# A change to a kernel

A Trainium2 kernel in raw Bass. Each change is traced through the code before it is run; then its result is given, and at the end why.

## The inputs

From the reference program:

~~~python
kernel_name = 'mk_flamingo_gated_d4_seqx_r8_30cc56'
~~~

The reference program's inputs, by name, type and shape:

~~~text
x: float32 [16, 64, 128]
ctx_1024: float32 [16, 64, 128]
fside_Bx16xSxS2_0: float32 [16, 16, 64, 64]
fside_SxS2_0: float32 [64, 64]
mask_BxS2_bf0: bool [16, 64]
mask_BxS_bf1: bool [16, 64]
g_xattn: float32 [4]
g_ffn: float32 [4]
L0_xattn_Wq: float32 [128, 128]
L0_xattn_bq: float32 [128]
L0_xattn_Wk: float32 [128, 128]
L0_xattn_bk: float32 [128]
L0_xattn_Wv: float32 [128, 128]
L0_xattn_bv: float32 [128]
L0_xattn_Wo: float32 [128, 128]
L0_xattn_bo: float32 [128]
L0_ffn_shared_up: float32 [512, 128]
L0_ffn_shared_gate: float32 [512, 128]
L0_ffn_shared_down: float32 [128, 512]
L0_ffn_routed_up: float32 [7, 512, 128]
L0_ffn_routed_gate: float32 [7, 512, 128]
L0_ffn_routed_down: float32 [7, 128, 512]
L0_ffn_router_w: float32 [7, 128]
L1_xattn_Wq: float32 [128, 128]
L1_xattn_bq: float32 [128]
L1_xattn_Wk: float32 [128, 128]
L1_xattn_bk: float32 [128]
L1_xattn_Wv: float32 [128, 128]
L1_xattn_bv: float32 [128]
L1_xattn_Wo: float32 [128, 128]
L1_xattn_bo: float32 [128]
L1_ffn_gate_w: float32 [16, 128]
L1_ffn_expert_bias: float32 [16]
L1_ffn_w1: float32 [16, 64, 128]
L1_ffn_b1: float32 [16, 64]
L1_ffn_w2: float32 [16, 128, 64]
L1_ffn_b2: float32 [16, 128]
L1_ffn_w3: float32 [16, 64, 128]
L1_ffn_b3: float32 [16, 64]
L1_ffn_sw1: float32 [128, 128]
L1_ffn_sb1: float32 [128]
L1_ffn_sw2: float32 [128, 128]
L1_ffn_sb2: float32 [128]
L1_ffn_sw3: float32 [128, 128]
L1_ffn_sb3: float32 [128]
L2_xattn_W_q: float32 [128, 128]
L2_xattn_b_q: float32 [128]
L2_xattn_W_k: float32 [128, 128]
L2_xattn_b_k: float32 [128]
L2_xattn_W_v: float32 [128, 128]
L2_xattn_b_v: float32 [128]
L2_xattn_W_o: float32 [128, 128]
L2_xattn_b_o: float32 [128]
L2_ffn_gate_w: float32 [16, 128]
L2_ffn_gate_b: float32 [16]
L2_ffn_We1: float32 [16, 128, 64]
L2_ffn_be1: float32 [16, 64]
L2_ffn_We2: float32 [16, 64, 128]
L2_ffn_be2: float32 [16, 128]
L2_ffn_We3: float32 [16, 128, 64]
L2_ffn_be3: float32 [16, 64]
L2_ffn_ws1: float32 [128, 128]
L2_ffn_bs1: float32 [128]
L2_ffn_ws2: float32 [128, 128]
L2_ffn_bs2: float32 [128]
L2_ffn_ws3: float32 [128, 128]
L2_ffn_bs3: float32 [128]
L3_xattn_W_q: float32 [128, 128]
L3_xattn_W_k: float32 [128, 128]
L3_xattn_W_v: float32 [128, 128]
L3_xattn_W_o: float32 [128, 128]
L3_ffn_W_router: float32 [8, 128]
L3_ffn_b_router: float32 [8]
L3_ffn_experts_inter: float32 [8, 128, 512]
L3_ffn_experts_out: float32 [8, 512, 128]
~~~

## The kernel

This version passes the check below. Parts that the changes do not touch are left out, as marked.

~~~python
from contextlib import ExitStack
import concourse.bass as bass
from concourse import mybir
ALU = mybir.AluOpType
ACT = mybir.ActivationFunctionType
AX_X = mybir.AxisListType.X
F32 = mybir.dt.float32
F16 = mybir.dt.float16
U8 = mybir.dt.uint8
P = 128
B, S, D = 16, 64, 128
HEADS, HD = 16, 8
LAYERS = 4
TILES = B * S // P
HALF = 512
HP = HEADS // 2
SCALE = HD ** -0.5
EPS = 1e-5
NEG = -1e30
CAPACITY = 160
EXPERTS = [7, 16, 16, 8]
ROUTER_AT = [0, 7, 23, 39]
CHUNKS = [32, 9, 9, 32]
PER_EXPERT = [4, 9, 9, 4]
MATS = [3, 3, 3, 2]
UNITS = [2 * c for c in CHUNKS]
UNIT_AT = [sum(UNITS[:l]) for l in range(LAYERS + 1)]
FFN_COLS = [CHUNKS[l] * MATS[l] * P for l in range(LAYERS)]
GRAIN = 768
AW_COLS = 14 * P
AW_FIRST = 5 * P
COMB = 17
SUMS = [16, 2, 2, 16]
TURN_AT = [2, 1, 1, 3]
NEXT_AT = [62, 12, 12]
KV_AT = 24
SPREAD = [(0, 2), (2, 5), (5, 8)]
COMB_TURN_AT = 8
COUNT_AT = 12
ROUTER_FIRST = 6
SUM_AT = [sum(SUMS[:l]) for l in range(LAYERS + 1)]
GRAINS = []
for _l in range(LAYERS):
    for _c in range(0, FFN_COLS[_l], GRAIN):
        GRAINS.append((_l, _c, min(GRAIN, FFN_COLS[_l] - _c)))
GRAIN_AT = [next(n for n, g in enumerate(GRAINS) if g[0] == l) for l in range(LAYERS)]
SPLIT_AT = [[range(2 * p, 2 * p + 2) for p in range(TILES)],
            [range(GRAIN_AT[1] + p, min(GRAIN_AT[1] + p + 1, GRAIN_AT[2])) for p in range(TILES)],
            [range(GRAIN_AT[2] + 2 * p, min(GRAIN_AT[2] + 2 * p + 2, len(GRAINS))) for p in range(TILES)],
            [range(0)] * TILES]
assert [n for layer in SPLIT_AT for r in layer for n in r] == list(range(len(GRAINS)))
def unit(l, u):
    if l in (0, 3):
        k = PER_EXPERT[l]
        e, t, place = u // (2 * k), u // k % 2, u % k
        return k * e + place, t, e, place
    if u < 2:
        return 0, u, 0, 0
    k = CHUNKS[l] - 1
    return 1 + (u - 2) % k, (u - 2) // k, 0, 1 + (u - 2) % k
def once(l, t=0):
    return (1, 2 + t, 4 + t, 6)[l]
def mat(l, m):
    return m if l == 0 else 2 + 3 * l + m
def bc_last(ap, n):
    return ap.unsqueeze(len(ap.shape)).broadcast_to(list(ap.shape) + [n])
def bc_mid(ap, n):
    return ap.unsqueeze(1).broadcast_to([ap.shape[0], n, ap.shape[1]])
def build(nc, a):
    ctx = ExitStack()
    with ctx:
        def sb(name, shape, dt=F32):
            return ctx.enter_context(nc.sbuf_tensor(name, shape, dt))
        def sem(name):
            return ctx.enter_context(nc.semaphore(name))
        bank = [ctx.enter_context(nc.psum_tensor(f"bank{i}", [P, 512], F32)) for i in range(8)]
        X = sb("X", [P, TILES, D])
        XN = sb("XN", [P, TILES // 2, D])
        xT = sb("xT", [P, 2, B * S], F16)
        QZ = sb("QZ", [P, 2, 2, B * S], F16)
        KT = sb("KT", [P, 2, B * S], F16)
        KM = sb("KM", [P, 2, HD, B * S], F16)
        VH = sb("VH", [P, B, HP, 2, HD + 1], F16)
        VL = sb("VL", [P, B, HP, 2, HD + 1], F16)
        CT = sb("CT", [P, 2, B, 2, S], F16)
        AW = sb("AW", [P, 2, 14, P], F16)
        WA = sb("WA", [P, 2, FFN_COLS[0]], F16)
        WB = sb("WB", [P, 2, FFN_COLS[1]], F16)
        stage = sb("stage", [P, 2, GRAIN])
        CB = sb("CB", [P, TILES, HALF])
        work = sb("work", [P, 4096])
        ident = sb("ident", [P, P])
        before = sb("before", [P, P], F16)
        ones16 = sb("ones16", [P, P], F16)
        ones8 = sb("ones8", [P, TILES])
        expo = sb("expo", [P, TILES])
        cols = sb("cols", [P, 50])
        rope = sb("rope", [P, 2, S])
        BO = sb("BO", [P, LAYERS, D])
        TG = sb("TG", [P, 8])
        RW = sb("RW", [P, 2, 47], F16)
        rw32 = sb("rw32", [P, 47])
        RB = sb("RB", [P, 40])
        SXS = sb("SXS", [P, S])
        base = sb("base", [P, TILES, S])
        pad8 = sb("pad8", [P, TILES, S], U8)
        qm8 = sb("qm8", [P, TILES], U8)
        QM = sb("QM", [P, TILES])
        B2 = sb("B2", [COMB, 2, D])
        REV = sb("REV", [P, HEADS])
        bn = sb("bn", [P, TILES, 6])
        mv = sb("mv", [P, TILES, 2])
        veps = sb("veps", [P, TILES])
        rstd = sb("rstd", [P, TILES])
        top = sb("top", [P, 2, HEADS])
        rden = sb("rden", [P, 2, HEADS])
        ON = [sb(f"ON{i}", [P, D]) for i in range(2)]
        OT = sb("OT", [P, P])
        WO = sb("WO", [P, LAYERS, P])
        rt = [sb(f"rt{i}", [P, TILES * 16]) for i in range(8)]
        rs = [sb(f"rs{i}", [P, 32]) for i in range(8)]
        mask16 = sb("mask16", [P, TILES * 8], F16)
        spare = sb("spare", [P, 1])
        comb = sb("comb", [P, TILES * COMB])
        combT = sb("combT", [COMB, B * S])
        BIAS = CB[:, 0:4, :].rearrange("p (i a) (h k) -> p i (a h) k", a=2, k=S)
        prob = [work[:, 0:1024], work[:, 1024:2048]]
        PT = [[work[:, at:at + 512].bitcast(F16) for at in (lo, lo + 512)] for lo in (2048, 3072)]
        gated = [work[:, 0:512], work[:, 512:1024]]
        h32 = [work[:, 1024:1536], work[:, 1536:2048]]
        hh = work[:, 2048:3072].bitcast(F16).rearrange("p (s n) -> p s n", s=4)
        hl = work[:, 3072:4096].bitcast(F16).rearrange("p (s n) -> p s n", s=4)
        raw = WB[:, :, :].rearrange("p a n -> p (a n)").bitcast(F32)
        comb_dram = nc.dram_tensor("comb_scratch", [2, COMB, B * S], F32, kind="Internal").ap()
        names = """first_in consts_in rw_in aw0_in aw_in ctx_in x_in fside_in0 fside_in1 stage_in0 stage_in1 km_in km_zero
        comb_out comb_in0 comb_in1 comb_in2 out_done
        ident_made consts_made tanh_made table_used q_zero aw_hi aw_lo ctx_hi ctx_lo rw_hi rw_lo
        dve_step pool_step split_hi split_lo bias_ready
        var_ready rstd_ready xn_ready xn_turned xh_ready xl_ready
        k_proj k_rot k_hi k_lo v_proj v_hi v_lo q_proj q_rot q_hi q_lo
        scores maxima shifted shifted_last probs pt_turned pt_hi pt_lo pv o_norm o_turned ot_ready y_done x_attn
        logits copied exp_in exp_out counts_in counts comb_ready comb_turned combT_ready
        gate_done up_done silu_done h32_done hh_done hl_done down_done sum_done sum_read x_out""".split()
        s = {n: sem(n) for n in names}
        def aw(i, hl):
            return AW[:, hl, i, :]
        def weight(l, chunk, m, hl):
            at = (chunk * MATS[l] + m) * P
            return (WA if l in (0, 3) else WB)[:, hl, at:at + P]
        def grain_of(l, chunk):
            return GRAIN_AT[l] + ((chunk + 1) * MATS[l] * P - 1) // GRAIN + 1
        def turn_bank(n, t):
            return bank[0 if n % 2 and t == 0 else 6 + t]
        def acc_bank(l, e, t):
            return bank[4 + t + (2 * (e % 2) if l == 3 else 0)]
        CONTEXT = [("k", 0), ("k", 1), ("v", 0), ("v", 1), ("v", 2), ("v", 3)]
        def context_bank(l, i):
            return bank[((0, 1, 2, 3, 4, 5), (6, 7) * 3, (4, 5, 7, 6, 4, 5), (4, 5, 7, 6, 4, 5))[l][i]]
        def context_frees(l, i):
            return None if l == 0 or i < 2 or (l > 1 and i < 4) else CONTEXT[i - 2 if l == 1 else i - 4]
        def context_at(l, u):
            if l == 0:
                return [u - KV_AT] if KV_AT <= u < KV_AT + len(CONTEXT) else []
            return range(2, len(CONTEXT)) if l < 3 and u == 1 else []
        def query_bank(l, t):
            return bank[t] if l == 0 else bank[4 + 3 * t]
        block = ctx.enter_context(nc.Block())
        @block.sync
        def _(sp):
            sp.dma_start(X[:, :, :], a["x"].rearrange("(t p) d -> p t d", p=P)).then_inc(s["x_in"], 16)
            sp.dma_start(raw[:, 0:AW_FIRST], a["attn_w"][:, 0:AW_FIRST]).then_inc(s["aw0_in"], 16)
            sp.dma_start(raw[:, AW_COLS:AW_COLS + B * S], a["ctxT"]).then_inc(s["ctx_in"], 16)
            for dst, src in ((cols[:, :], a["cols"]), (rope[:, :, :], a["rope"]),
                             (TG[:, :], a["gates"].partition_broadcast(P))):
                sp.dma_start(dst, src).then_inc(s["first_in"], 16)
            sp.dma_start(raw[:, AW_FIRST:AW_COLS], a["attn_w"][:, AW_FIRST:AW_COLS]).then_inc(s["aw_in"], 16)
            sp.dma_start(rw32[:, :], a["router_w"]).then_inc(s["rw_in"], 16)
            for dst, src in (
                (BO[:, :, :], a["bo"].partition_broadcast(P)),
                (RB[:, :], a["router_b"].partition_broadcast(P)), (SXS[:, :], a["sxs"]),
                (pad8[0:S, :, :], a["pad"][0].partition_broadcast(S)),
                (pad8[S:P, :, :], a["pad"][1].partition_broadcast(S)),
                (qm8[:, :], a["qmask"]), (B2[:, :, :], a["b2"]), (WO[:, :, :], a["wo"]),
            ):
                sp.dma_start(dst, src).then_inc(s["consts_in"], 16)
            def load_grain(n):
                l, c, w = GRAINS[n]
                if n >= 2:
                    sp.wait_ge(s["split_lo"], n - 1)
                sp.dma_start(stage[:, n % 2, 0:w], a[f"ffn_w{l}"][:, c:c + w]).then_inc(s[f"stage_in{n % 2}"], 16)
            def place_keys(l):
                sp.wait_ge(s["k_lo"], 2 * l + 2)
                if l == 0:
                    sp.wait_ge(s["km_zero"], 2)
                else:
                    sp.wait_ge(s["scores"], TILES * l)
                for j in range(HD):
                    for r in (0, S):
                        lo = r + HD * j
                        sp.dma_start(KM[lo:lo + HD, :, j, :], KT[lo:lo + HD, :, :]).then_inc(s["km_in"], 16)
            def load_fside(p):
                if p >= 2:
                    sp.wait_ge(s["shifted"], TILES + p - 1)
                sp.dma_start(BIAS[:, p % 2, :, :].rearrange("p h k -> p (h k)"),
                             a["fside"][p]).then_inc(s[f"fside_in{p % 2}"], 16)
            def spread_comb(l, t):
                half = slice(HALF * t, HALF * t + HALF)
                sp.wait_ge(s["combT_ready"], 2 * (l - 1) + t + 1)
                sp.dma_start(comb_dram[l - 1, :, half], combT[:, half]).then_inc(s["comb_out"], 16)
                sp.wait_ge(s["comb_out"], 16 * (2 * (l - 1) + t + 1))
                for g, (lo, hi) in enumerate(SPREAD):
                    if t:
                        sp.wait_ge(s["h32_done"], UNIT_AT[l] + 2 + hi)
                    for e in range(2):
                        rows = comb_dram[l - 1, 1:COMB, half].rearrange("(j e) n -> e j n", e=2)[e, lo:hi]
                        sp.dma_start(CB[S * e:S * e + S, lo:hi, :], rows.partition_broadcast(S)
                                     ).then_inc(s[f"comb_in{g}"], 16)
            for n in range(2):
                load_grain(n)
            place_keys(0)
            for n in range(2, GRAIN_AT[1]):
                load_grain(n)
            load_fside(0)
            load_fside(1)
            place_keys(1)
            for n in range(GRAIN_AT[1], GRAIN_AT[1] + 2):
                load_grain(n)
            for p in range(2, TILES):
                load_fside(p)
                if GRAIN_AT[1] + p < GRAIN_AT[2] + 2:
                    load_grain(GRAIN_AT[1] + p)
            spread_comb(1, 0)
            place_keys(2)
            spread_comb(1, 1)
            for n in range(GRAIN_AT[2] + 2, len(GRAINS)):
                load_grain(n)
            spread_comb(2, 0)
            place_keys(3)
            spread_comb(2, 1)
            for t in range(2):
                sp.wait_ge(s["sum_read"], SUM_AT[4] - 1 + t)
                sp.dma_start(a["out"].rearrange("(t p) d -> p t d", p=P)[:, 4 * t:4 * t + 4, :],
                             X[:, 4 * t:4 * t + 4, :]).then_inc(s["out_done"], 16)
            sp.wait_ge(s["out_done"], 32)
        @block.gpsimd
        def _(pool):
            steps = [0]
            def step(ins):
                steps[0] += 1
                ins.then_inc(s["pool_step"], 1)
            def settle():
                pool.wait_ge(s["pool_step"], steps[0])
            def link(ins):
                step(ins)
                settle()
            link(pool.memset(ident[:, :], 0.0))
            link(pool.memset(before[:, :], 1.0))
            link(pool.memset(expo[:, :], -0.5))
            pool.affine_select(out=ident[:, :], in_=ident[:, :], compare_op=ALU.not_equal, fill=1.0, base=0,
                               pattern=[[-1, P]], channel_multiplier=1).then_inc(s["ident_made"], 1)
            pool.wait_ge(s["ident_made"], 1)
            def powers(n, t):
                pool.wait_ge(s["var_ready"], 2 * n + t + 1)
                pool.tensor_tensor(rstd[:, 4 * t:4 * t + 4], veps[:, 4 * t:4 * t + 4],
                                   expo[:, 4 * t:4 * t + 4], ALU.pow).then_inc(s["rstd_ready"], 1)
                pool.wait_ge(s["rstd_ready"], 2 * n + t + 1)
            powers(0, 0)
            powers(0, 1)
            pool.memset(QZ[:, :, :, :].rearrange("p r h n -> p (r h n)").bitcast(F32), 0.0).then_inc(s["q_zero"], 1)
            pool.wait_ge(s["q_zero"], 1)
            for hl_ in range(2):
                pool.memset(KM[:, hl_, :, :].rearrange("p j n -> p (j n)").bitcast(F32), 0.0
                            ).then_inc(s["km_zero"], 1)
                pool.wait_ge(s["km_zero"], hl_ + 1)
            for v in (VH, VL):
                link(pool.memset(v[:, :, :, :, :].rearrange("p b h e d -> p (b h e d)"), 0.0))
            for e in range(2):
                link(pool.memset(VH[S * e:S * e + S, :, :, e, HD], 1.0))
            link(pool.affine_select(out=before[:, :], in_=before[:, :], compare_op=ALU.is_gt, fill=0.0, base=0,
                                    pattern=[[1, P]], channel_multiplier=-1))
            link(pool.memset(ones16[:, :], 1.0))
            link(pool.memset(ones8[:, :], 1.0))
            for j in range(HEADS):
                link(pool.memset(REV[:, j:j + 1], float(HEADS - j)))
            pool.memset(REV[:, 0:1], float(HEADS)).then_inc(s["consts_made"], 1)
            pool.wait_ge(s["consts_made"], 1)
            def low_grain(n):
                l, c, w = GRAINS[n]
                dst = WA if l in (0, 3) else WB
                pool.wait_ge(s["split_hi"], n + 1)
                pool.tensor_tensor(dst[:, 1, c:c + w], stage[:, n % 2, 0:w], dst[:, 0, c:c + w],
                                   ALU.subtract).then_inc(s["split_lo"], 1)
                pool.wait_ge(s["split_lo"], n + 1)
            def low_halves(l):
                at = UNIT_AT[l]
                for u in range(UNITS[l]):
                    pool.wait_ge(s["hh_done"], at + u + 1)
                    if u >= 4:
                        pool.wait_ge(s["down_done"], at + u - 3)
                    pool.tensor_tensor(hl[:, u % 4, :], h32[u % 2], hh[:, u % 4, :], ALU.subtract
                                       ).then_inc(s["hl_done"], 1)
                    pool.wait_ge(s["hl_done"], at + u + 1)
                    if u == NEXT_AT[l]:
                        powers(2 * l + 2, 0)
            def shift(p):
                pool.wait_ge(s["maxima"], p + 1)
                dst = prob[p % 2][:, HALF:2 * HALF].rearrange("p (h k) -> p h k", h=HD)
                pool.tensor_tensor(dst, dst, bc_last(top[:, p % 2, HD:2 * HD], S), ALU.subtract
                                   ).then_inc(s["shifted_last"], 1)
                pool.wait_ge(s["shifted_last"], p + 1)
            def add_bias(p):
                pool.wait_ge(s[f"fside_in{p % 2}"], 16 * (p // 2 + 1))
                if p == 0:
                    pool.wait_ge(s["copied"], 1)
                if p >= 2:
                    pool.wait_ge(s["shifted"], TILES + p - 1)
                pool.tensor_tensor(BIAS[:, p % 2, :, :], BIAS[:, p % 2, :, :], bc_mid(base[:, p, :], HEADS),
                                   ALU.add).then_inc(s["bias_ready"], 1)
                pool.wait_ge(s["bias_ready"], p + 1)
            for l in range(LAYERS):
                if l == 1:
                    powers(2 * l, 0)
                if l:
                    powers(2 * l, 1)
                for p in range(TILES):
                    if l == 1 and p == 0:
                        add_bias(0)
                    if l == 1:
                        shift(p)
                    if l == 1 and p + 1 < TILES:
                        add_bias(p + 1)
                    if p == TILES - 1:
                        powers(2 * l + 1, 0)
                    for n in SPLIT_AT[l][p]:
                        low_grain(n)
                powers(2 * l + 1, 1)
                if l in (1, 2):
                    low_halves(l)
        @block.scalar
        def _(act):
            def split_weights(lo, hi, arrived):
                act.wait_ge(s[arrived], 16)
                act.activation(AW[:, 0, lo:hi, :].rearrange("p i n -> p (i n)"), raw[:, P * lo:P * hi], ACT.Copy
                               ).then_inc(s["aw_hi"], 1)
            def keys(l, t):
                dst = KT[:, 0, HALF * t:HALF * t + HALF]
                if t == 0 and l:
                    act.wait_ge(s["km_in"], 256 * l)
                if l == 0:
                    act.wait_ge(s["k_rot"], t + 1)
                    act.activation(dst, work[:, HALF * t:HALF * t + HALF], ACT.Copy).then_inc(s["k_hi"], 1)
                else:
                    act.wait_ge(s["k_proj"], 2 * l + t + 1)
                    act.activation(dst, context_bank(l, t)[:, :], ACT.Identity, bias=cols[:, 3 * l + 1:3 * l + 2]
                                   ).then_inc(s["k_hi"], 1)
            def values(l, j):
                if l == 0:
                    act.wait_ge(s["consts_made"], 1)
                else:
                    act.wait_ge(s["pv"], TILES * l)
                act.wait_ge(s["v_proj"], 4 * l + j + 1)
                for e in range(2):
                    rows = slice(S * e, S * e + S)
                    src = context_bank(l, 2 + j)[rows, :].rearrange("p (b h e d) -> p (b h) e d", b=4, h=HP, e=2)
                    dst = VH[rows, 4 * j:4 * j + 4, :, e, 0:HD].rearrange("p b h d -> p (b h) d")
                    ins = act.activation(dst, src[:, :, e, :], ACT.Copy)
                ins.then_inc(s["v_hi"], 1)
            def context(l, i):
                kind, part = CONTEXT[i]
                (keys if kind == "k" else values)(l, part)
            tables = [0]
            def load_table(kind):
                if tables[0]:
                    act.wait_ge(s["table_used"], tables[0])
                else:
                    act.wait_ge(s["consts_made"], 1)
                act.activation(spare[:, :], ones8[:, 0:1], kind).then_inc(s["table_used"], 1)
                tables[0] += 1
            def turned(n, t):
                act.wait_ge(s["xn_turned"], 2 * n + t + 1)
                act.activation(xT[:, 0, HALF * t:HALF * t + HALF], turn_bank(n, t)[:, :], ACT.Copy
                               ).then_inc(s["xh_ready"], 1)
            def queries(l, t):
                if l == 0:
                    act.wait_ge(s["q_zero"], 1)
                    act.wait_ge(s["q_rot"], t + 1)
                else:
                    act.wait_ge(s["q_proj"], 2 * l + t + 1)
                    if t == 0:
                        act.wait_ge(s["scores"], TILES * l)
                for r in range(2):
                    rows = slice(S * r, S * r + S)
                    dst = QZ[rows, r, 0, HALF * t:HALF * t + HALF]
                    if l == 0:
                        ins = act.activation(dst, work[rows, HALF * t:HALF * t + HALF], ACT.Copy)
                    else:
                        ins = act.activation(dst, query_bank(l, t)[rows, :], ACT.Identity, bias=cols[rows, 3 * l:3 * l + 1])
                ins.then_inc(s["q_hi"], 1)
            def high_grain(n):
                l, c, w = GRAINS[n]
                act.wait_ge(s[f"stage_in{n % 2}"], 16 * (n // 2 + 1))
                if n == GRAIN_AT[1]:
                    act.wait_ge(s["aw_lo"], 2)
                    act.wait_ge(s["ctx_lo"], 2)
                if n == GRAIN_AT[2]:
                    act.wait_ge(s["down_done"], UNIT_AT[2])
                if n == GRAIN_AT[3]:
                    act.wait_ge(s["down_done"], UNIT_AT[1])
                act.activation((WA if l in (0, 3) else WB)[:, 0, c:c + w], stage[:, n % 2, 0:w], ACT.Copy
                               ).then_inc(s["split_hi"], 1)
            def attention(l):
                exp_scale = 2.0 if l == 1 else SCALE
                for k in range(TILES + 4):
                    if 1 <= k <= TILES:
                        i = TILES * l + k - 1
                        for g in range(2):
                            act.wait_ge(s["pt_turned"], 2 * i + g + 1)
                            if i >= 2:
                                act.wait_ge(s["pv"], i - 1)
                            act.activation(PT[i % 2][0][:, HALF * g:HALF * g + HALF], bank[4 + g][:, :], ACT.Copy
                                           ).then_inc(s["pt_hi"], 1)
                    if l and k == 1:
                        turned(2 * l, 1)
                    if l and k == 2:
                        queries(l, 1)
                    if 3 <= k < TILES + 3:
                        i = TILES * l + k - 3
                        act.wait_ge(s["o_turned"], i + 1)
                        act.wait_ge(s["y_done"], i)
                        act.activation(OT[:, :], bank[7][:, 0:P], ACT.Identity, bias=cols[:, 3 * l + 2:3 * l + 3]
                                       ).then_inc(s["ot_ready"], 1)
                    if k < TILES:
                        i = TILES * l + k
                        act.wait_ge(s["shifted"], i + 1)
                        if l == 1:
                            act.wait_ge(s["shifted_last"], k + 1)
                        act.activation(prob[k % 2], prob[k % 2], ACT.Exp, scale=exp_scale).then_inc(s["probs"], 1)
                    if k < TILES:
                        for n in SPLIT_AT[l][k]:
                            high_grain(n)
                    if k == TILES:
                        turned(2 * l + 1, 0)
                    if l in (1, 2) and k == TILES + 2:
                        exponent(l, 0)
                    if l == 0 and k == TILES + 1:
                        load_table(ACT.Silu)
            def exponent(l, t=0):
                n = EXPERTS[l] * TILES // (2 if l in (1, 2) else 1)
                act.wait_ge(s["exp_in"], once(l, t))
                act.activation(rt[1][:, 0:n], rt[1][:, 0:n], ACT.Exp, scale=-1.0 if l == 1 else 1.0
                               ).then_inc(s["exp_out"], 1)
            def spread(l, t):
                act.wait_ge(s["comb_turned"], 2 * (l - 1) + t + 1)
                if l == 2:
                    act.wait_ge(s["sum_done"], 1 + t)
                    act.wait_ge(s["comb_out"], 16 * (1 + t))
                act.activation(combT[:, HALF * t:HALF * t + HALF], bank[6][0:COMB, :], ACT.Copy
                               ).then_inc(s["combT_ready"], 1)
            def ffn(l):
                at = UNIT_AT[l]
                if l in (1, 2):
                    turned(2 * l + 1, 1)
                    context(l + 1, 0)
                    context(l + 1, 1)
                    spread(l, 0)
                    exponent(l, 1)
                for u in range(UNITS[l] + 1):
                    if l == 3 and u < UNITS[l]:
                        act.wait_ge(s["gate_done"], at + u + 1)
                        if u >= 4:
                            act.wait_ge(s["down_done"], at + u - 3)
                        act.activation(hh[:, u % 4, :], bank[u % 4][:, :], ACT.Relu).then_inc(s["hh_done"], 1)
                    if l < 3 and u < UNITS[l]:
                        c = unit(l, u)[0]
                        act.wait_ge(s["gate_done"], at + u + 1)
                        if u >= 2:
                            act.wait_ge(s["h32_done"], at + u - 1)
                        kind = {"bias": cols[:, 12 + 18 * (l - 1) + c:13 + 18 * (l - 1) + c]} if l else {}
                        act.activation(gated[u % 2], bank[u % 2][:, :], ACT.Silu, **kind).then_inc(s["silu_done"], 1)
                    if l < 3 and u >= 1:
                        v = u - 1
                        act.wait_ge(s["h32_done"], at + v + 1)
                        if v >= 4:
                            act.wait_ge(s["down_done"], at + v - 3)
                        act.activation(hh[:, v % 4, :], h32[v % 2], ACT.Copy).then_inc(s["hh_done"], 1)
                    for i in context_at(l, u):
                        context(l + 1, i)
                    if l in (0, 3) and u == TURN_AT[l]:
                        turned(2 * l + 1, 1)
                    if l in (0, 3) and u == ROUTER_FIRST:
                        exponent(l)
                    if l in (1, 2) and u == COMB_TURN_AT:
                        spread(l, 1)
                    if l in (1, 2) and u == NEXT_AT[l] + 2:
                        turned(2 * l + 2, 0)
                    if l in (1, 2) and u == NEXT_AT[l] + 4:
                        queries(l + 1, 0)
            split_weights(0, 5, "aw0_in")
            act.wait_ge(s["ctx_in"], 16)
            ctx32 = raw[:, AW_COLS:AW_COLS + B * S].rearrange("p (b k) -> p b k", b=B)
            for e in range(2):
                act.activation(CT[:, 0, :, e, :], ctx32, ACT.Copy).then_inc(s["ctx_hi"], 1)
            turned(0, 0)
            turned(0, 1)
            act.wait_ge(s["first_in"], 48)
            act.activation(TG[:, :], TG[:, :], ACT.Tanh).then_inc(s["tanh_made"], 1)
            for i in range(len(CONTEXT)):
                context(0, i)
            queries(0, 0)
            queries(0, 1)
            split_weights(5, 14, "aw_in")
            act.wait_ge(s["rw_in"], 16)
            act.activation(RW[:, 0, :], rw32[:, :], ACT.Copy).then_inc(s["rw_hi"], 1)
            for l in range(LAYERS):
                if l == 1:
                    turned(2 * l, 0)
                    queries(l, 0)
                load_table(ACT.Exp)
                attention(l)
                ffn(l)
        @block.tensor
        def _(pe):
            def three(out, lhsT, rhs, start=True, stop=True):
                pe.matmul(out, lhsT(0), rhs(0), start=start, stop=False, skip_group_check=True)
                pe.matmul(out, lhsT(1), rhs(0), start=False, stop=False, skip_group_check=True)
                return pe.matmul(out, lhsT(0), rhs(1), start=False, stop=stop, skip_group_check=True)
            def project(out, w, src, t):
                return three(out, lambda h: aw(w, h), lambda h: src(h)[:, HALF * t:HALF * t + HALF] if src else
                             CT[:, h, 8 * t:8 * t + 8, 0, :])
            def keys(l, t):
                mm = project(context_bank(l, t)[:, :].rearrange("p (b k) -> p b k", b=8), mat(l, 1), None, t)
                if l == 0:
                    mm = project(bank[6 + t][:, :].rearrange("p (b k) -> p b k", b=8), mat(0, 4), None, t)
                mm.then_inc(s["k_proj"], 1)
            def values(l, j):
                for b in range(4):
                    mm = three(context_bank(l, 2 + j)[:, P * b:P * b + P],
                               lambda h: CT[:, h, 4 * j + b, :, :].rearrange("p e k -> p (e k)"),
                               lambda h: aw(mat(l, 2), h), start=(b == 0))
                mm.then_inc(s["v_proj"], 1)
            def context(l, i):
                kind, part = CONTEXT[i]
                if l == 0 and i == 0:
                    pe.wait_ge(s["aw_lo"], 1)
                    pe.wait_ge(s["ctx_lo"], 2)
                    pe.wait_ge(s["xl_ready"], 2)
                if l and i == 0:
                    pe.wait_ge(s["aw_lo"], 2)
                    pe.wait_ge(s["pt_lo"], 2 * TILES * l)
                if i == (0 if l == 1 else 2) and l:
                    pe.wait_ge(s["exp_in"], once(l - 1, 1))
                    if l > 1:
                        pe.wait_ge(s["combT_ready"], 2 * (l - 2) + 1)
                if context_frees(l, i):
                    last, at = context_frees(l, i)
                    pe.wait_ge(s[f"{last}_lo"], (2 if last == "k" else 4) * l + at + 1)
                (keys if kind == "k" else values)(l, part)
            def turn_normed(n, t):
                if n == 0 and t == 0:
                    pe.wait_ge(s["ident_made"], 1)
                if n and n % 2 == 0 and t == 0:
                    pe.wait_ge(s["v_lo"], 2 * n + 4)
                pe.wait_ge(s["xn_ready"], 2 * n + t + 1)
                for q in range(4):
                    mm = pe.transpose(turn_bank(n, t)[:, P * q:P * q + P], XN[:, q, :], ident[:, :])
                mm.then_inc(s["xn_turned"], 1)
            def xn_split(n, t):
                pe.wait_ge(s["xh_ready"], 2 * n + t + 1)
                pe.wait_ge(s["xl_ready"], 2 * n + t + 1)
            def queries(l, t):
                xn_split(2 * l, t)
                if l == 0:
                    pe.wait_ge(s["k_rot"], t + 1)
                    pe.wait_ge(s["v_lo"], t + 1)
                mm = project(query_bank(l, t)[:, :], mat(l, 0), lambda h: xT[:, h, :], t)
                if l == 0:
                    mm = project(bank[2 + t][:, :], mat(0, 3), lambda h: xT[:, h, :], t)
                mm.then_inc(s["q_proj"], 1)
            def take_scores(l, p):
                i = TILES * l + p
                if p == 0:
                    pe.wait_ge(s["km_in"], 256 * (l + 1))
                if p % 4 == 0:
                    pe.wait_ge(s["q_hi"], 2 * l + p // 4 + 1)
                    pe.wait_ge(s["q_lo"], 2 * l + p // 4 + 1)
                if p >= 2:
                    pe.wait_ge(s["shifted"], i - 1)
                for ha, hb in ((0, 0), (1, 0), (0, 1)):
                    for r in range(2):
                        for b in range(2):
                            tok = slice(P * p + S * b, P * p + S * b + S)
                            mm = pe.matmul(bank[2 * (p % 2) + r][S * b:S * b + S, :].rearrange("p (j k) -> p j k", j=HD),
                                           QZ[:, r, ha, tok], KM[:, hb, :, tok],
                                           start=(ha == 0 and hb == 0), stop=(hb == 1))
                mm.then_inc(s["scores"], 1)
            def turn_probs(l, p):
                i = TILES * l + p
                pe.wait_ge(s["probs"], i + 1)
                for g in range(2):
                    if i >= 1:
                        pe.wait_ge(s["pt_lo"], 2 * i - 1 + g)
                    for q in range(4):
                        at = (4 * g + q) * P
                        mm = pe.transpose(bank[4 + g][:, P * q:P * q + P], prob[p % 2][:, at:at + P], ident[:, :])
                    mm.then_inc(s["pt_turned"], 1)
            def weigh_values(l, p):
                i = TILES * l + p
                if p == 0:
                    pe.wait_ge(s["v_lo"], 4 * (l + 1))
                if i == 0:
                    pe.wait_ge(s["consts_made"], 1)
# ... lines 612 to 625 left out
            def turn_out(l, p):
                i = TILES * l + p
                pe.wait_ge(s["o_norm"], i + 1)
                if i >= 1:
                    pe.wait_ge(s["x_attn"], i)
                if p == 0:
                    pe.wait_ge(s["q_lo"], 2 * l + 2)
                pe.transpose(bank[7][:, 0:P], ON[p % 2][:, :], ident[:, :]).then_inc(s["o_turned"], 1)
            def project_out(l, p):
                i = TILES * l + p
                if i == 0:
                    pe.wait_ge(s["consts_in"], 16 * 8)
                pe.wait_ge(s["ot_ready"], i + 1)
                pe.matmul(bank[7][:, P:2 * P], OT[:, :], WO[:, l, :], start=True, stop=True,
                          skip_group_check=True).then_inc(s["y_done"], 1)
            def attention(l):
                take_scores(l, 0)
                for k in range(TILES + 3):
                    if 1 <= k <= TILES:
                        turn_probs(l, k - 1)
                    if 3 <= k < TILES + 3:
                        turn_out(l, k - 3)
                    if l and k == 1:
                        turn_normed(2 * l, 1)
                    if l and k == 2:
                        queries(l, 1)
                    if l in (1, 2) and k == TILES + 2:
                        logits(l, 0)
                    if k + 1 < TILES:
                        take_scores(l, k + 1)
                    if 2 <= k < TILES + 2:
                        weigh_values(l, k - 2)
                    if k == TILES:
                        pe.wait_ge(s["shifted"], TILES * (l + 1))
                        turn_normed(2 * l + 1, 0)
                    if 3 <= k < TILES + 3:
                        project_out(l, k - 3)
                    if k == TILES + (1 if l in (0, 3) else 2):
                        slice_in(l, 0)
            def slice_in(l, u):
                at = UNIT_AT[l]
                c, t = unit(l, u)[0:2]
                xn_split(2 * l + 1, t)
                pe.wait_ge(s["split_lo"], grain_of(l, c))
                rhs = lambda h: xT[:, h, HALF * t:HALF * t + HALF]
                if l == 3:
# ... lines 672 to 681 left out
            def logits(l, t=0):
                experts = EXPERTS[l]
                halves = l in (1, 2)
                xn_split(2 * l + 1, t if halves else 1)
                if l == 0:
                    pe.wait_ge(s["rw_lo"], 1)
                for q in range(TILES // 2 if halves else TILES):
                    tile = (4 * t + q) * P
                    mm = three(bank[1 if halves and t == 0 else 7][:, experts * q:experts * q + experts],
                               lambda h: xT[:, h, tile:tile + P],
                               lambda h: RW[:, h, ROUTER_AT[l]:ROUTER_AT[l] + experts], start=(q == 0))
                mm.then_inc(s["logits"], 1)
            def ffn(l):
                at = UNIT_AT[l]
                def second_half():
                    pe.wait_ge(s["x_attn"], TILES * (l + 1))
                    turn_normed(2 * l + 1, 1)
# ... lines 699 to 724 left out
                def turn_comb(t):
                    pe.wait_ge(s["comb_ready"], once(l, t))
                    if t == 0:
                        pe.wait_ge(s["o_norm"], TILES * (l + 1))
                    else:
                        pe.wait_ge(s["combT_ready"], 2 * (l - 1) + 1)
                        if l < 3:
                            pe.wait_ge(s["v_lo"], 4 * (l + 2))
                    for q in range(4):
                        at_ = COMB * (4 * t + q)
                        mm = pe.transpose(bank[6][0:COMB, P * q:P * q + P], comb[:, at_:at_ + COMB], ident[:, :])
                    mm.then_inc(s["comb_turned"], 1)
                def count():
                    pe.wait_ge(s["counts_in"], 1)
                    pe.wait_ge(s["consts_made"], 1)
                    pe.matmul(bank[7][:, 0:64], before[:, :], mask16[:, :], start=True, stop=False,
                              skip_group_check=True)
                    for q in range(TILES - 1):
                        mm = pe.matmul(bank[7][:, 8 * q + 8:64].rearrange("p (t e) -> p t e", e=8), ones16[:, :],
                                       bc_mid(mask16[:, 8 * q:8 * q + 8], TILES - 1 - q),
                                       start=False, stop=(q == TILES - 2), skip_group_check=True)
                    mm.then_inc(s["counts"], 1)
# ... lines 747 to 774 left out
            turn_normed(0, 1)
            for i in range(len(CONTEXT)):
                context(0, i)
            for l in range(LAYERS):
# ... lines 779 to 785 left out
        def _(dve):
            steps = [0]
            def step(ins):
                steps[0] += 1
                ins.then_inc(s["dve_step"], 1)
            def settle():
                dve.wait_ge(s["dve_step"], steps[0])
            def link(ins):
                step(ins)
                settle()
            tt, ts, stt = dve.tensor_tensor, dve.tensor_scalar, dve.scalar_tensor_tensor
            def split_weights(lo, hi, n):
                dve.wait_ge(s["aw_hi"], n)
                tt(AW[:, 1, lo:hi, :].rearrange("p i n -> p (i n)"), raw[:, P * lo:P * hi],
                   AW[:, 0, lo:hi, :].rearrange("p i n -> p (i n)"), ALU.subtract).then_inc(s["aw_lo"], 1)
            def split_context():
                dve.wait_ge(s["ctx_hi"], 2)
                ctx32 = raw[:, AW_COLS:AW_COLS + B * S].rearrange("p (b k) -> p b k", b=B)
                for e in range(2):
                    tt(CT[:, 1, :, e, :], ctx32, CT[:, 0, :, e, :], ALU.subtract).then_inc(s["ctx_lo"], 1)
            def prepare():
                dve.wait_ge(s["rw_hi"], 1)
                tt(RW[:, 1, :], rw32[:, :], RW[:, 0, :], ALU.subtract).then_inc(s["rw_lo"], 1)
                dve.wait_ge(s["consts_in"], 16 * 8)
                step(dve.tensor_copy(QM[:, :], qm8[:, :]))
                link(ts(base[:, :, :], pad8[:, :, :], NEG, None, ALU.mult))
                stt(base[:, :, :], bc_mid(SXS[:, :], TILES), 0.5, base[:, :, :], ALU.mult, ALU.add
                    ).then_inc(s["copied"], 1)
            def rotate(l, sem_in, count, even, swap, b0, b1, done, t):
                dve.wait_ge(s[sem_in], count)
                ra = work[:, HALF * t:HALF * t + HALF].rearrange("p (b k) -> p b k", b=8)
                rb = work[:, 1024 + HALF * t:1024 + HALF * t + HALF].rearrange("p (b k) -> p b k", b=8)
                step(stt(ra, even[:, :].rearrange("p (b k) -> p b k", b=8), cols[:, b0:b0 + 1],
                         bc_mid(rope[:, 0, :], 8), ALU.add, ALU.mult))
                link(stt(rb, swap[:, :].rearrange("p (b k) -> p b k", b=8), cols[:, b1:b1 + 1],
                         bc_mid(rope[:, 1, :], 8), ALU.add, ALU.mult))
                tt(ra, ra, rb, ALU.add).then_inc(s[done], 1)
            def keys(l, t):
                dve.wait_ge(s["k_hi"], 2 * l + t + 1)
                half = slice(HALF * t, HALF * t + HALF)
                if l == 0:
                    tt(KT[:, 1, half], work[:, half], KT[:, 0, half], ALU.subtract).then_inc(s["k_lo"], 1)
                else:
                    stt(KT[:, 1, half], context_bank(l, t)[:, :], cols[:, 3 * l + 1:3 * l + 2], KT[:, 0, half],
                        ALU.add, ALU.subtract).then_inc(s["k_lo"], 1)
            def values(l, j):
                dve.wait_ge(s["v_hi"], 4 * l + j + 1)
                for e in range(2):
                    rows = slice(S * e, S * e + S)
                    src = context_bank(l, 2 + j)[rows, :].rearrange("p (b h e d) -> p (b h) e d", b=4, h=HP, e=2)
                    hi, lo = (v[rows, 4 * j:4 * j + 4, :, e, 0:HD].rearrange("p b h d -> p (b h) d")
                              for v in (VH, VL))
                    ins = tt(lo, src[:, :, e, :], hi, ALU.subtract)
                ins.then_inc(s["v_lo"], 1)
            def context(l, i):
                kind, part = CONTEXT[i]
                (keys if kind == "k" else values)(l, part)
# ... lines 843 to 856 left out
            def normalise_tokens(n, t):
                dve.wait_ge(s["rstd_ready"], 2 * n + t + 1)
                if n or t:
                    dve.wait_ge(s["xn_turned"], 2 * n + t)
                for q in range(4):
                    tile = 4 * t + q
                    ins = ts(XN[:, q, :], X[:, tile, :], mv[:, tile, 0:1], rstd[:, tile:tile + 1],
                             ALU.subtract, ALU.mult)
                ins.then_inc(s["xn_ready"], 1)
            def turned(n, t):
                dve.wait_ge(s["xh_ready"], 2 * n + t + 1)
                half = slice(HALF * t, HALF * t + HALF)
                tt(xT[:, 1, half], turn_bank(n, t)[:, :], xT[:, 0, half], ALU.subtract).then_inc(s["xl_ready"], 1)
            def queries(l, t):
                dve.wait_ge(s["q_hi"], 2 * l + t + 1)
                for r in range(2):
                    rows = slice(S * r, S * r + S)
                    half = slice(HALF * t, HALF * t + HALF)
                    if l == 0:
                        ins = tt(QZ[rows, r, 1, half], work[rows, half], QZ[rows, r, 0, half], ALU.subtract)
                    else:
                        ins = stt(QZ[rows, r, 1, half], query_bank(l, t)[rows, :], cols[rows, 3 * l:3 * l + 1],
                                  QZ[rows, r, 0, half], ALU.add, ALU.subtract)
                ins.then_inc(s["q_lo"], 1)
            def attention(l):
                outputs = bank[6][:, 0:HEADS * (HD + 1)].rearrange("p (h d) -> p h d", h=HEADS)
                def shift(p, before_last):
# ... lines 884 to 892 left out
                    seen = []
                    for ps, dst, heads in pairs:
                        if l == 3:
                            ins = ts(dst, ps, 50.0 / SCALE, -50.0 / SCALE, ALU.min, ALU.max)
                        elif l == 1:
                            step(stt(dst, ps, SCALE / 2, BIAS[:, p % 2, heads, :], ALU.mult, ALU.add))
                        else:
                            step(dve.tensor_reduce(top[:, p % 2, heads], ps, AX_X, ALU.max))
# ... lines 901 to 910 left out
                    elif l != 3:
                        for (ps, dst, heads), n in zip(pairs, seen):
                            dve.wait_ge(s["dve_step"], n)
                            ins = tt(dst, ps, bc_last(top[:, p % 2, heads], S), ALU.subtract)
                    ins.then_inc(s["shifted"], 1)
                def invert_sums(p):
                    dve.wait_ge(s["pv"], TILES * l + p + 1)
                    step(dve.reciprocal(rden[:, p % 2, :], outputs[:, :, HD]))
                def normalise(p):
                    i = TILES * l + p
                    settle()
                    if l == 3:
                        link(ts(rden[:, p % 2, :], rden[:, p % 2, :], QM[:, p:p + 1], None, ALU.mult))
                    if i >= 2:
                        dve.wait_ge(s["o_turned"], i - 1)
                    tt(ON[p % 2][:, :].rearrange("p (h d) -> p h d", h=HEADS), outputs[:, :, 0:HD],
                       bc_last(rden[:, p % 2, :], HD), ALU.mult).then_inc(s["o_norm"], 1)
                def add_out(p):
                    i = TILES * l + p
                    dve.wait_ge(s["y_done"], i + 1)
                    stt(X[:, p, :], bank[7][:, P:2 * P], TG[:, l:l + 1], X[:, p, :], ALU.mult, ALU.add
                        ).then_inc(s["x_attn"], 1)
                def first_stats(p):
                    dve.wait_ge(s["x_attn"], TILES * l + p + 1)
                    step(dve.bn_stats(bn[:, p, :], X[:, p, :]))
                def last_stats(p):
                    settle()
                    step(dve.bn_aggr(mv[:, p, :], bn[:, p, :]))
# ... lines 939 to 980 left out
            def router(l, part, t=0):
                G = TILES // 2 if l in (1, 2) else TILES
# ... lines 983 to 985 left out
                T = [r[:, 0:n] for r in rt]
                def first_max(src, sel, small, small2, tmp, groups, width):
                    sm, sm2 = small[:, 0:groups], small2[:, 0:groups]
                    link(dve.tensor_reduce(sm, v3(src, groups), AX_X, ALU.max))
                    link(tt(v3(sel, groups), v3(src, groups), bc_last(sm, width), ALU.is_equal))
                    link(tt(v3(tmp, groups), v3(sel, groups), bc_mid(REV[:, HEADS - width:HEADS], groups), ALU.mult))
                    link(dve.tensor_reduce(sm2, v3(tmp, groups), AX_X, ALU.max))
                    link(tt(v3(sel, groups), v3(tmp, groups), bc_last(sm2, width), ALU.is_equal))
                def largest(src, groups, width):
                    w = groups * width
                    first_max(src, T[3][:, 0:w], rs[0], rs[1], T[4][:, 0:w], groups, width)
                    link(stt(T[5][:, 0:w], T[3][:, 0:w], NEG, src, ALU.mult, ALU.add))
                def second(groups, width):
                    w = groups * width
                    first_max(T[5][:, 0:w], T[6][:, 0:w], rs[2], rs[1], T[4][:, 0:w], groups, width)
                    link(tt(T[3][:, 0:w], T[3][:, 0:w], T[6][:, 0:w], ALU.add))
# ... lines 1002 to 1071 left out
            def ffn(l):
# ... lines 1073 to 1093 left out
                def rest(u):
                    dve.wait_ge(s["hh_done"], at + u + 1)
                    if u >= 4:
                        dve.wait_ge(s["down_done"], at + u - 3)
                    if l == 3:
                        stt(hl[:, u % 4, :], bank[u % 4][:, :], 0.0, hh[:, u % 4, :], ALU.max, ALU.subtract
                            ).then_inc(s["hl_done"], 1)
                    else:
                        tt(hl[:, u % 4, :], h32[u % 2], hh[:, u % 4, :], ALU.subtract).then_inc(s["hl_done"], 1)
# ... lines 1103 to 1123 left out
                for u in range(UNITS[l] + 3):
# ... lines 1125 to 1164 left out
                    elif u > ROUTER_FIRST + 8:
                        sums(u - 3)
            dve.wait_ge(s["x_in"], 16)
            variance(0, 0, True)
            variance(0, 1, True)
# ... lines 1170 to 1174 left out
            turned(0, 1)
            dve.wait_ge(s["first_in"], 48)
            for t in range(2):
                rotate(0, "k_proj", t + 1, bank[t], bank[6 + t], 1, 49, "k_rot", t)
            for i in range(len(CONTEXT)):
                context(0, i)
            for t in range(2):
# ... lines 1182 to 1193 left out
def kernel(**inputs):
# ... lines 1195 to 1217 left out
    rope = np.stack([np.tile(np.cos(angle), (HEADS, 1)), np.tile(np.sin(angle) * sign, (HEADS, 1))], 1)
    def slices(*ms):
        return np.stack(ms, 2).reshape(P, -1)
    def wide(m):
        return m.reshape(P, -1, P)
    def tall(m):
        return m.reshape(-1, P, P).transpose(1, 0, 2)
    def hidden(first, rest, flip):
        parts = ([first] if first is not None else []) + list(rest)
        return [p.T for p in parts] if flip else parts
# ... lines 1228 to 1262 left out
    aps = {k: nc.dram_tensor(f"in_{k}", x.shape, mybir.dt.from_np(x.dtype), kind="ExternalInput").ap()
           for k, x in arrays.items()}
    aps["out"] = nc.dram_tensor("out_x", (B * S, D), F32, kind="ExternalOutput").ap()
# ... lines 1266 to 1269 left out
~~~

## The check

Each version is built for the chip and then run in the instruction-level simulator with its race detector on. The run must end, and the outputs must be finite and agree with the reference within bounds. A version can fail by a data race, a semaphore race, a deadlock, NaN or inf, wrong values, a read of memory that it has not written, or a refusal by the build. The simulator fills memory that was never written with NaN and refuses most reads of bytes that still belong to an earlier tile.

## Change 1, to the kernel above

~~~diff
--- before.py
+++ after.py
@@ -27,6 +27,7 @@
 UNIT_AT = [sum(UNITS[:l]) for l in range(LAYERS + 1)]
 FFN_COLS = [CHUNKS[l] * MATS[l] * P for l in range(LAYERS)]
 GRAIN = 768
+STAGES = 4
 AW_COLS = 14 * P
 AW_FIRST = 5 * P
 COMB = 17
@@ -86,7 +87,7 @@
         AW = sb("AW", [P, 2, 14, P], F16)
         WA = sb("WA", [P, 2, FFN_COLS[0]], F16)
         WB = sb("WB", [P, 2, FFN_COLS[1]], F16)
-        stage = sb("stage", [P, 2, GRAIN])
+        stage = sb("stage", [P, STAGES, GRAIN])
         CB = sb("CB", [P, TILES, HALF])
         work = sb("work", [P, 4096])
         ident = sb("ident", [P, P])
@@ -132,7 +133,7 @@
         hl = work[:, 3072:4096].bitcast(F16).rearrange("p (s n) -> p s n", s=4)
         raw = WB[:, :, :].rearrange("p a n -> p (a n)").bitcast(F32)
         comb_dram = nc.dram_tensor("comb_scratch", [2, COMB, B * S], F32, kind="Internal").ap()
-        names = """first_in consts_in rw_in aw0_in aw_in ctx_in x_in fside_in0 fside_in1 stage_in0 stage_in1 km_in km_zero
+        names = """first_in consts_in rw_in aw0_in aw_in ctx_in x_in fside_in0 fside_in1 stage_in0 stage_in1 stage_in2 stage_in3 km_in km_zero
         comb_out comb_in0 comb_in1 comb_in2 out_done
         ident_made consts_made tanh_made table_used q_zero aw_hi aw_lo ctx_hi ctx_lo rw_hi rw_lo
         dve_step pool_step split_hi split_lo bias_ready
@@ -185,9 +186,9 @@
                 sp.dma_start(dst, src).then_inc(s["consts_in"], 16)
             def load_grain(n):
                 l, c, w = GRAINS[n]
-                if n >= 2:
-                    sp.wait_ge(s["split_lo"], n - 1)
-                sp.dma_start(stage[:, n % 2, 0:w], a[f"ffn_w{l}"][:, c:c + w]).then_inc(s[f"stage_in{n % 2}"], 16)
+                if n >= STAGES:
+                    sp.wait_ge(s["split_lo"], n - STAGES + 1)
+                sp.dma_start(stage[:, n % STAGES, 0:w], a[f"ffn_w{l}"][:, c:c + w]).then_inc(s[f"stage_in{n % STAGES}"], 16)
             def place_keys(l):
                 sp.wait_ge(s["k_lo"], 2 * l + 2)
                 if l == 0:
@@ -215,24 +216,24 @@
                         rows = comb_dram[l - 1, 1:COMB, half].rearrange("(j e) n -> e j n", e=2)[e, lo:hi]
                         sp.dma_start(CB[S * e:S * e + S, lo:hi, :], rows.partition_broadcast(S)
                                      ).then_inc(s[f"comb_in{g}"], 16)
-            for n in range(2):
+            for n in range(STAGES):
                 load_grain(n)
             place_keys(0)
-            for n in range(2, GRAIN_AT[1]):
+            for n in range(STAGES, GRAIN_AT[1]):
                 load_grain(n)
             load_fside(0)
             load_fside(1)
             place_keys(1)
-            for n in range(GRAIN_AT[1], GRAIN_AT[1] + 2):
+            for n in range(GRAIN_AT[1], GRAIN_AT[1] + STAGES):
                 load_grain(n)
             for p in range(2, TILES):
                 load_fside(p)
-                if GRAIN_AT[1] + p < GRAIN_AT[2] + 2:
-                    load_grain(GRAIN_AT[1] + p)
+                if GRAIN_AT[1] + STAGES + p - 2 < GRAIN_AT[2] + STAGES:
+                    load_grain(GRAIN_AT[1] + STAGES + p - 2)
             spread_comb(1, 0)
             place_keys(2)
             spread_comb(1, 1)
-            for n in range(GRAIN_AT[2] + 2, len(GRAINS)):
+            for n in range(GRAIN_AT[2] + STAGES, len(GRAINS)):
                 load_grain(n)
             spread_comb(2, 0)
             place_keys(3)
@@ -288,7 +289,7 @@
                 l, c, w = GRAINS[n]
                 dst = WA if l in (0, 3) else WB
                 pool.wait_ge(s["split_hi"], n + 1)
-                pool.tensor_tensor(dst[:, 1, c:c + w], stage[:, n % 2, 0:w], dst[:, 0, c:c + w],
+                pool.tensor_tensor(dst[:, 1, c:c + w], stage[:, n % STAGES, 0:w], dst[:, 0, c:c + w],
                                    ALU.subtract).then_inc(s["split_lo"], 1)
                 pool.wait_ge(s["split_lo"], n + 1)
             def low_halves(l):
@@ -398,7 +399,7 @@
                 ins.then_inc(s["q_hi"], 1)
             def high_grain(n):
                 l, c, w = GRAINS[n]
-                act.wait_ge(s[f"stage_in{n % 2}"], 16 * (n // 2 + 1))
+                act.wait_ge(s[f"stage_in{n % STAGES}"], 16 * (n // STAGES + 1))
                 if n == GRAIN_AT[1]:
                     act.wait_ge(s["aw_lo"], 2)
                     act.wait_ge(s["ctx_lo"], 2)
@@ -406,7 +407,7 @@
                     act.wait_ge(s["down_done"], UNIT_AT[2])
                 if n == GRAIN_AT[3]:
                     act.wait_ge(s["down_done"], UNIT_AT[1])
-                act.activation((WA if l in (0, 3) else WB)[:, 0, c:c + w], stage[:, n % 2, 0:w], ACT.Copy
+                act.activation((WA if l in (0, 3) else WB)[:, 0, c:c + w], stage[:, n % STAGES, 0:w], ACT.Copy
                                ).then_inc(s["split_hi"], 1)
             def attention(l):
                 exp_scale = 2.0 if l == 1 else SCALE
~~~

### Trace

1. The hunks in order.
 - `STAGES = 4` is a new module constant.
 - `stage` grows from `[P, 2, GRAIN]` to `[P, STAGES, GRAIN]` in SBUF.
 - `names` gains `stage_in2` and `stage_in3`.
 - `load_grain` now uses slot `n % STAGES`, its semaphore, and the wait `split_lo >= n - STAGES + 1`.
 - The sync program's load ranges move: the prologue, the range before `GRAIN_AT[1]`, the block of layer 1, the per-`p` loads and the tail.
 - Pool `low_grain` reads slot `n % STAGES`.
 - ACT `high_grain` waits on `stage_in{n % STAGES}` at `16 * (n // STAGES + 1)` and reads that slot.

2. Grain numbers. `FFN_COLS` is [12288, 3456, 3456, 8192]. With 768 columns per grain that gives 16, 5, 5 and 11 grains, 37 in all, and `GRAIN_AT` = [0, 16, 21, 26]. `SPLIT_AT` splits 0..15 in layer 0 (two per tile), 16..20 in layer 1 (one per tile for p = 0..4), and 21..36 in layer 2 (two per tile).

3. Is every grain loaded exactly once and in order? The prologue loads 0..3, then 4..15, then 16..19. The `p` loop loads 18 + p while that is below 25: p = 2 gives 20, p = 6 gives 24, and p = 7 gives 25, which is refused. The tail is `range(25, 37)`. The sequence is 0..36 with no gap and no repeat.

4. Can a load overwrite a slot still being read? Load 4 writes slot 0 and waits `split_lo >= 1`. That value is posted by `low_grain(0)`, which itself waited `split_hi >= 1`, so both readers of grain 0 are done. In the middle, load 20 writes slot 0 and waits `split_lo >= 17`, posted by `low_grain(16)`, the last reader of slot 0. Load 36 waits 33, posted by `low_grain(32)`, again slot 0. Loads 0..3 go to slots never used before and need no wait. The reuse distance is four everywhere, and the wait matches it.

5. Can a reader see a slot before its data? `high_grain(3)` waits `stage_in3 >= 16`, the first load on that semaphore. `high_grain(16)` waits `stage_in0 >= 80`, and grains 0, 4, 8, 12, 16 make five loads. `high_grain(36)` waits 160, and slot 0 has ten loads by then. `low_grain(n)` waits `split_hi >= n + 1`, which follows the ACT wait on the same data. All reads are covered.

6. Can two DMAs in flight share one of these semaphores? The Trainium skill's DMA page warns that a completion count of 16 is filled by independent engines, so two DMAs in flight on one semaphore can satisfy a wait early. Load n+4 is issued only after `split_lo >= n + 1`, hence after ACT has passed its wait for grain n. Only one transfer per slot semaphore is outstanding. Four loads in flight use four separate semaphores, so this closes.

7. Does the new order create a cycle on the sync queue? Loads 0..3 wait for nothing, so `place_keys(0)` is reached without any split. It waits `k_lo >= 2` and `km_zero >= 2`, neither of which needs a grain. Loads 4..15 wait `split_lo` 1..12, supplied by layer 0 splits whose data is already loaded: grains 0 and 1 at tile 0, then 2 and 3 at tile 1. `place_keys(1)` follows with all sixteen layer 0 grains issued, so the layer 0 FFN has its weights and can reach the context work of layer 1.

8. In layer 1, loads 16..19 wait 13..16, all posted by layer 0. Load 20 comes after `load_fside(2)`, which waits `shifted >= 9`, and then waits `split_lo >= 17`, posted by grain 16 at tile 0. For p = 3, 4, 5, 6 the waits are 18, 19, 20, 21, from grains 17..20 at tiles 1..4. `load_fside(7)` then comes after grain 20 is split at tile 4. Does Pool's tile 4 split need fside 7? Its order is `shift(4)`, `add_bias(5)`, `low_grain(20)`; it needs fside 5, issued before load 23. The previous version had the wait 15 + p at the same place. No cycle.

9. In layer 2, `spread_comb(1, 0)`, `place_keys(2)` and `spread_comb(1, 1)` now come after grains 21..24 are issued, where it used to be 21 and 22. Load 24 waits only 21, a layer 1 value. Load 25 waits 22, from grain 21 at tile 0 of layer 2; the data for tiles 0 and 1 is already in place. Loads 26..36 wait 23..33, each four grains behind. `high_grain(21)` waits `down_done >= UNIT_AT[2]`; early loads touch only `stage`, so WB is still not overwritten early. `high_grain(26)` keeps its own wait for WA.

10. Does PE weight readiness change? `grain_of` counts `split_lo` by grain number, not by slot, so it is unaffected. Parts of `slice_in` and `ffn` are left out, but the printed weight wait, in `slice_in`, uses `split_lo`.

11. Space: `stage` goes from 6144 to 12288 bytes per partition. The sum in bytes: X 4096, XN 2048, xT 4096, QZ 8192, KT 4096, KM 32768, VH and VL 9216, CT 8192, AW 7168, WA 49152, WB 13824 make 142848. With stage 12288, CB 16384 and work 16384 that is 187904.

12. The small buffers: ident 512, before and ones16 512, ones8 and expo 64, cols 200, rope 512, BO 2048, TG 32, RW and rw32 376, RB 160, SXS 256, base 2048, pad8 512, qm8 and QM 40, B2 1024, REV 64, bn 192, mv 64, veps and rstd 64, top and rden 256, ON 1024, OT 512, WO 2048, rt 4096, rs 1024, mask16 128, spare 4, comb 544, combT 4096. They add 22412, for 210316. The Trainium skill's SBUF page gives 224 KiB less 16 KiB of descriptor scratch, about 208 KiB. About 2,500 bytes remain. Rounding each small tensor up to 32 bytes costs about a hundred bytes, so it fits, though not by much.

13. Semaphores: the list has roughly ninety names, two more than before, against the 256 on the core, of which some are reserved. Operand shapes and dtypes of the DMA, ACT and Pool instructions stay `[P, w]` fp32 in SBUF; the slot stride of 3072 bytes keeps alignment.

14. Weighing: no fault was found. The riskiest new access is the reuse of a slot four grains later, closed by `sp.wait_ge(s["split_lo"], n - STAGES + 1)`. The remaining risk is the tight SBUF total, which fits by about 2.5 KiB. The forecast is a pass.

Verdict before the run: it passes the check (chance of passing: 92 in 100).

### Result

The version passed the check.

## Why change 1 passed

A near version deadlocked:

~~~text
DeadlockException: Deadlock detected!
simulate(): machine quiescent with 14 timeline(s) still parked — deadlock:
  Core 0: ACT waits for SP, SP waits for PL, PL waits for ACT.
  Core 0: ACT is stuck at I-1552 (Activation, kernel.py:410): stage_in1 (Sem110) is 96 and must be >= 112. SP I-210 (DMACopy, kernel.py:191) would add 16, but SP is stuck at it; 1 more instruction would add to it.
  Core 0: SP is stuck at I-210 (DMACopy, kernel.py:191): split_lo (Sem134) is 25 and must be >= 26. PL I-564 (TensorTensor, kernel.py:292) would add 1, but PL is stuck at it; 11 more instructions would add to it.
[cut]
~~~

From that version to this one:

~~~diff
--- before.py
+++ after.py
@@ -234,5 +234,5 @@
             place_keys(2)
             spread_comb(1, 1)
-            for n in range(GRAIN_AT[1] + STAGES + TILES - 2, len(GRAINS)):
+            for n in range(GRAIN_AT[2] + STAGES, len(GRAINS)):
                 load_grain(n)
             spread_comb(2, 0)
~~~

The easiest place to break was the sync queue's hand-written split of grains 0 to 36. Each grain must be loaded exactly once, because `high_grain` counts loads per slot with `16 * (n // STAGES + 1)`. This rule comes from the code.

The loop over `p` loads grain 18 + p only while that is below 25. It gives 20 to 24 for p = 2 to 6, and p = 7 gives nothing. `for n in range(GRAIN_AT[2] + STAGES, len(GRAINS))` starts at 25 and closes the gap.

The near version's tail starts at 16 + 4 + 8 - 2 = 26, as if p = 7 had also loaded, so grain 25 is never loaded. Slot 1 has then received grains 1, 5, 9, 13, 17 and 21, which is 96. `high_grain(25)` needs 16 * 7 = 112, as the message prints for `stage_in1`.

Pool has split grains 0 to 24, so `split_lo` is 25 and `low_grain(25)` waits for ACT. The sync queue goes on to grain 29, which waits `split_lo >= 26`. That load would add 16 to `stage_in1`, but with the wrong grain's data. The three queues wait in a ring, exactly as the message says.

Slot reuse is held by `sp.wait_ge(s["split_lo"], n - STAGES + 1)`, which follows both readers of the previous grain.

The trace in hindsight. The forecast was right. Step 3 decided it: it enumerated the loads 0 to 36 and noted that p = 7 is refused and the tail starts at 25, the very point where the near version breaks. Steps 4 to 6 close slot reuse, arrival counts and the one-transfer-per-semaphore question; steps 7 to 9 close the queue order.

No step that the forecast rests on is false. Step 13 is worded too widely: only the `stage` operands are fp32 in SBUF, since the loads read DRAM and `high_grain` and `low_grain` write F16 into `WA` or `WB`. The change leaves those operands alone.

The recount agrees: grains 16, 5, 5 and 11; waits 17 to 21 in layer 1; 210316 bytes with about 2,500 left.

The result settles the space doubt for this build and the readiness doubt of step 10, which rested partly on left-out lines of `slice_in` and `ffn`. A simulator pass settles nothing about the chip.

To carry over. When the depth of a staging ring changes and its loads are spread over several loops with a guard, list every index issued, including the trips the guard refuses. Then check that the next range starts at the first index not yet issued and that each per-slot count still matches its waits.
